# A change to a kernel

A Trainium2 kernel in raw Bass. Each change is traced through the code before it is run; then its result is given, and at the end why.

## The inputs

From the reference program:

~~~python
kernel_name = 'mk_early_fusion_d1_tok_img1024_r4_550f61'
~~~

The reference program's inputs, by name, type and shape:

~~~text
x: float32 [16, 3, 256, 256]
txt: float32 [16, 128, 256]
L0_tok_scharr: float32 [2, 1, 3, 3]
L0_attn_qkv_w: float32 [768, 256]
L0_attn_qkv_b: float32 [768]
L0_attn_proj_w: float32 [256, 256]
L0_attn_proj_b: float32 [256]
L0_ffn_gate_w: float32 [8, 256]
L0_ffn_gate_b: float32 [8]
L0_ffn_w1: float32 [8, 256, 352]
L0_ffn_b1: float32 [8, 352]
L0_ffn_w3: float32 [8, 256, 352]
L0_ffn_b3: float32 [8, 352]
L0_ffn_w2: float32 [8, 352, 256]
L0_ffn_b2: float32 [8, 256]
L0_ffn_sw1: float32 [256, 352]
L0_ffn_sb1: float32 [352]
L0_ffn_sw3: float32 [256, 352]
L0_ffn_sb3: float32 [352]
L0_ffn_sw2: float32 [352, 256]
L0_ffn_sb2: float32 [256]
~~~

## The kernel

This version passes the check below. Parts that the changes do not touch are left out, as marked.

~~~python
from contextlib import ExitStack
import concourse.bass as bass
from concourse import mybir
F32 = mybir.dt.float32
F16 = mybir.dt.float16
U32 = mybir.dt.uint32
I32 = mybir.dt.int32
ALU = mybir.AluOpType
ACT = mybir.ActivationFunctionType
AX = mybir.AxisListType.X
P = 128
IMG = 256
C = 256
KC = C // P
HEADS, HD = 16, 16
QUADS, G = 4, 4
WINDOW = 64
SCALE = HD ** -0.5
# ... lines 19 to 30 left out
BLK = 8
ORDER = (2, 3, 1, 0)
# ... lines 33 to 37 left out
def need(eng, sem, value):
    if not (isinstance(value, int) and value <= 0):
        eng.wait_ge(sem, value)
def program(nc, x, txt, scharr, qkv_w, qkv_b, proj_w, proj_b, gate_w, gate_b, w1, b1, w3, b3, w2, b2,
            sw1, sb1, sw3, sb3, sw2, sb2, k_ident, k_sel, k_own_dx, k_mask_a, k_mask_t, k_aug_k, k_turn_c,
            k_parity, k_before, k_tri, k_ebase, k_tile, out):
# ... lines 44 to 47 left out
    N = T * P
# ... lines 49 to 56 left out
    with ExitStack() as ctx:
        def sb(name, shape, dt=F32):
            return ctx.enter_context(nc.sbuf_tensor(name, shape, dt))
        ps = ctx.enter_context(nc.psum_tensor("ps", [P, 8, 512], F32))
        before = sb("before", [P, E, E])
# ... lines 62 to 82 left out
        tile_cum = sb("tile_cum", [1, E])
        tile_red = sb("tile_red", [1, 4, NT])
        tile_tab = sb("tile_tab", [1, 2, NT], I32)
        w1_h = sb("w1_h", [P, EA, KC, HID], F16)
        w1_l = sb("w1_l", [P, EA, KC, HID], F16)
        w3_h = sb("w3_h", [P, EA, KC, HID], F16)
        w3_l = sb("w3_l", [P, EA, KC, HID], F16)
        w2_h = sb("w2_h", [P, EA, HC, C], F16)
        w2_l = sb("w2_l", [P, EA, HC, C], F16)
        with ExitStack() as pa:
            def sa(name, shape, dt=F32):
                return pa.enter_context(nc.sbuf_tensor(name, shape, dt))
            stage = sa("stage", [P, 2 * NW + HC * C])
            nat = stage[:, 0:8 * C].rearrange("p (j c) -> p j c", c=C)
# ... lines 97 to 103 stand in the diff
            taps = sa("taps", [P, 6])
            conv_h = sa("conv_h", [P, 2, 32], F16)
            conv_l = sa("conv_l", [P, 2, 32], F16)
            strip = sa("strip", [P, 2, BLK, IMG], F16)
            bq4 = sa("bq4", [P, 6])
            bv = sa("bv", [P, C])
            pb = sa("pb", [P, C])
            gb = sa("gb", [P, E])
            qkvT_h = sa("qkvT_h", [P, KC, 3 * C], F16)
            qkvT_l = sa("qkvT_l", [P, KC, 3 * C], F16)
            projT_h = sa("projT_h", [P, KC, C], F16)
            projT_l = sa("projT_l", [P, KC, C], F16)
            gateT_h = sa("gateT_h", [P, KC, E], F16)
            gateT_l = sa("gateT_l", [P, KC, E], F16)
# ... lines 118 to 131 left out
            q_n = sa("q_n", [P, 2, N], F16)
            q_h = sa("q_h", [P, 2, 2, N], F16)
            q_l = sa("q_l", [P, 2, N], F16)
            k_h = sa("k_h", [P, 2, N], F16)
            k_l = sa("k_l", [P, 2, N], F16)
            v_pad = sa("v_pad", [P, T, HEADS, 2 * HD])
# ... lines 138 to 142 left out
            mx = sa("mx", [P, 2, T, P], F16)
            k_a = sa("k_a", [P, QUADS, N], F16)
            aug_r = sa("aug_r", [P, N], F16)
            prob = sa("prob", [P, 2, G, N])
            flat = prob[:, :, :, :].rearrange("p a g n -> p (a g n)")
# ... lines 148 to 184 left out
            xe_h = se("xe_h", [P, 2, KC, TW], F16)
            xe_l = se("xe_l", [P, 2, KC, TW], F16)
            yo = se("yo", [P, 2, 2, C])
            x2c = se("x2c", [P, 2, 2, KC, N], F16)
            h1c = se("h1c", [P, 2, T, C])
            yg = se("yg", [P, 2, T, 2, C])
            idxc = se("idxc", [P, 2, T, 2], U32)
            acc = se("acc", [P, 2, T, C])
            u3 = se("u3", [P, 2, N])
            prd = se("prd", [P, 2, N])
            hs = se("hs", [P, 2, N])
            hT_h = se("hT_h", [P, 2, HC, N], F16)
            hT_l = se("hT_l", [P, 2, HC, N], F16)
        s = {n: ctx.enter_context(nc.semaphore(n)) for n in (
# ... lines 199 to 205 stand in the diff
            "total", "padidx", "padsc", "tab", "tabc",
            "xg0", "xg1", "xT3", "xeh", "xel", "up", "u3", "prod", "silu", "hl", "yps", "yo", "st0", "st1",
            "cx0", "cx1", "ch0", "ch1", "idxc", "g0", "g1", "cup", "cu3", "cprod", "csilu", "chl", "cyps", "gated", "bgated",
            "cacc", "cfirst", "cdone", "co0", "co1")}
        N_CONST, N_CONST2 = 5, 8
        def mm3(out_ap, lh, ll, rh, rl, start, stop):
            nc.tensor.matmul(out_ap, lh, rh, start=start, stop=False)
            nc.tensor.matmul(out_ap, lh, rl, start=False, stop=False)
            return nc.tensor.matmul(out_ap, ll, rh, start=False, stop=stop)
        def row(v):
            return v.rearrange("(a n) -> a n", a=1)
        def rows_of(c):
            return P if c < HC - 1 else HLAST
        def bank_tiles(k):
            return ps[:, FB + k, :].rearrange("p (t d) -> p t d", t=2) if k == 0 else ps[:, FB + 1:FB + 2, 0:C]
        def own_half(v):
            return bass.AP(tensor=v.tensor, offset=v.offset, ap=[v.ap[0], v.ap[1], [4 * HD, HEADS // 2], [3 * HD, 2], [1, HD]])
# ... lines 223 to 230 left out
        def groups(eng, count, body, per=2, value=None):
            def group(j, end):
                seen = {}
                def read(at):
                    if at not in seen:
                        seen[at] = value(j + at)
                    return seen[at]
# ... lines 238 to 246 left out
        def _(sp):
# ... lines 248 to 259 left out
            def strips(n):
                sp.wait_ge(s["gray_st"], 64 + 32 * n + 32)
                for a in range(2):
                    for dx in range(3):
                        line = gray_d[a, 0:DXR, dx:dx + IMG]
                        src = bass.AP(tensor=line.tensor, offset=line.offset, ap=[line.ap[0], [32 * (IMG + 2), BLK], [1, IMG]])
                        sp.dma_start(strip[DXR * dx:DXR * (dx + 1), a], src).then_inc(s["strip"], 16)
            load_x(0)
            sp.dma_start(filt[:, :, :].rearrange("p j n -> p (j n)"), scharr.rearrange("a b c d -> b (a c d)").to_broadcast([P, 18])).then_inc(s["consts_f"], 16)
            for dst, src in ((sel, k_sel), (own_dx, k_own_dx)):
                sp.dma_start(dst[:], src).then_inc(s["consts_f"], 16)
# ... lines 271 to 274 left out
            sp.dma_start(nat[:, 0:6, :], qkv_w.rearrange("(j p) c -> p j c", p=P)).then_inc(s["nat_in"], 16)
            sp.dma_start(ident[:], k_ident).then_inc(s["nat_in"], 16)
            sp.dma_start(nat[:, 6:8, :], proj_w.rearrange("(j p) c -> p j c", p=P)).then_inc(s["nat_in"], 16)
            sp.dma_start(gate_n[:, :], gate_w).then_inc(s["nat_in"], 16)
            sp.dma_start(rows_qb[:, :], qkv_b.rearrange("(j p) -> j p", p=P)).then_inc(s["nat_in"], 16)
            sp.wait_ge(s["pads"], 2)
            for dst, be, bs in ((rows_b1, b1, sb1), (rows_b3, b3, sb3)):
                f = dst[:, :, :].rearrange("e c p -> e (c p)")
                sp.dma_start(f[0:E, 0:HID], be).then_inc(s["rb_in"], 16)
                sp.dma_start(f[E:EA, 0:HID], row(bs)).then_inc(s["rb_in"], 16)
            gray_out(0)
            load_x(1)
            load_txt(0)
# ... lines 288 to 294 stand in the diff
            for dst, src in ((before, k_before), (tri, k_tri), (ebase, k_ebase), (tile_no, k_tile)):
                sp.dma_start(dst[:], src).then_inc(s["consts2"], 16)
            sp.wait_ge(s["strip"], 96)
            gray_out(1)
            sp.wait_ge(s["conv"], 2)
            strips(1)
            def store(n):
                need(sp, s["h1s"], n + 1)
                sp.dma_start(h1_d[n], h1[:, :, :]).then_inc(s["h1_out"], 16)
                need(sp, s["x2l"], n + 1)
                sp.dma_start(x2_d[n], x2[:, :, :, :]).then_inc(s["x2_out"], 16)
            def swap(n, ch):
                sp.wait_ge(s["sum"], 4 * n + 2 * ch + 2)
                need(sp, s["lnd"], 2 * n + ch)
                need(sp, s["aof"], 2 * n + ch)
                for g in range(G):
                    lo, hi = slice(32 * g, 32 * g + HD), slice(32 * g + HD, 32 * g + 2 * HD)
# ... lines 312 to 322 stand in the diff
                    gray_out(i + 2)
# ... lines 324 to 331 stand in the diff
            def rows(dram, r):
                return dram[bass.ds(r, TW), :].rearrange("(t p) d -> p t d", p=P)
            sp.wait_ge(s["total"], 1)
            sp.wait_ge(s["scat"], 96 * B)
            sp.wait_ge(s["x2_out"], 16 * B)
            sp.wait_ge(s["h1_out"], 16 * B)
            sp.wait_ge(s["padidx"], 1)
            for e in range(E):
                behind = sp.value_load(pad_row[0:1, e:e + 1], min_val=0, max_val=E * REGION - TW)
                sp.dma_start(rows(xs_d, behind), zrow[:, :].rearrange("p (a c) -> p a c", a=1).to_broadcast([P, 2, C])).then_inc(s["padsc"], 16)
            sp.wait_ge(s["padsc"], 16 * E)
            sp.wait_ge(s["tab"], 1)
            def load_tile(j, par, used):
# ... lines 345 to 375 left out
        def _(pe):
# ... lines 377 to 403 left out
            def turn_rows(src, sem):
                for k in range(KC):
                    for t in range(T):
                        last = nc.tensor.transpose(ps[:, FB + k, t * P:(t + 1) * P], src[:, t, k * P:(k + 1) * P], ident[:, :])
                last.then_inc(sem, 1)
            def qk(n, c):
                for k in range(KC):
                    w = slice(c * P, (c + 1) * P)
                    last = mm3(ps[:, FB + (c < 2), 0:N], qkvT_h[:, k, w], qkvT_l[:, k, w], xT_h[:, k, :], xT_l[:, k, :],
                               k == 0, k == KC - 1)
                last.then_inc(s["qk"], 1)
            def by_rows(lh, ll, rh, rl, sem, tiles=range(T)):
                for t in tiles:
                    for k in range(KC):
                        r = slice(t * P, (t + 1) * P)
                        last = mm3(ps[:, FB + t // 2, (t % 2) * C:(t % 2 + 1) * C], lh[:, k, r], ll[:, k, r],
                                   rh[:, k], rl[:, k], k == 0, k == KC - 1)
                if t == T - 1:
                    last.then_inc(sem, 1)
# ... lines 423 to 429 stand in the diff
                                     start=False, stop=False, skip_group_check=True)
                for t in range(T):
                    for f in range(2):
                        n0 = t * P + HALF * f
                        lo = max(0, n0 - WINDOW)
                        for g in ORDER:
                            r = slice(32 * g, 32 * g + 32)
                            last = nc.tensor.matmul(ps[HALF * f:HALF * (f + 1), g, (t + 1) * P - (n0 + HALF - lo):(t + 1) * P], q_h[r, pr, c, n0:n0 + HALF],
                                                    k_h[r, c, lo:n0 + HALF], start=False, stop=True, skip_group_check=True)
                last.then_inc(s["smax"], 1)
            def masks(heads):
                for g in heads:
                    nc.tensor.matmul(ps[:, g, 0:N], ident_h[:, :], mask_t[:, :].rearrange("p (a w) -> p a w", a=1).to_broadcast([P, T, P]),
                                     start=True, stop=False, skip_group_check=True)
            def masks_and_turn(n, q):
                pe.wait_ge(s["mx"], 8 * n + 2 * q + 1)
                masks((2, 3))
                pe.wait_ge(s["mx"], 8 * n + 2 * q + 2)
                masks((0, 1))
                for t in range(T):
                    last = nc.tensor.matmul(ps[:, t, N:512], mx[:, q % 2, t, :], ident_h[:, :], start=False, stop=True, skip_group_check=True)
                last.then_inc(s["mxT"], 1)
# ... lines 452 to 458 stand in the diff
                            m0 = j * P + HALF * f
                            w = min(P, N - m0)
                            km, qn = slice(m0, m0 + HALF), slice(m0, m0 + w)
                            for g in ORDER:
                                r = slice(32 * g, 32 * g + 32)
                                kk, qq = ((k_h[r, c, km], q_h[r, pr, c, qn]), (k_l[r, c, km], q_h[r, pr, c, qn]), (k_a[r, q, km], aug_r[r, qn]))[step]
                                last = nc.tensor.matmul(ps[HALF * f:HALF * (f + 1), g, j * P:j * P + w], kk, qq, start=False, stop=step == 2,
                                                        skip_group_check=True)
# ... lines 467 to 473 stand in the diff
                        w = min(P, N - m0)
                        for g in range(G):
                            last = nc.tensor.matmul(ps[32 * g:32 * g + 32, 4 + f, m0:m0 + w], v_pad[HALF * f:HALF * (f + 1), j, head_of(q, g), :],
                                                    prob[HALF * f:HALF * (f + 1), q % 2, g, j * P:j * P + w], start=True, stop=True,
                                                    skip_group_check=True)
                last.then_inc(s["av"], 1)
            def gate(n):
                for t in range(T):
                    for k in range(KC):
                        r = slice(t * P, (t + 1) * P)
                        last = mm3(ps[:, FB + 1, C + t * E:C + (t + 1) * E], x2[:, 0, k, r], x2[:, 1, k, r], gateT_h[:, k, :], gateT_l[:, k, :],
                                   k == 0, k == KC - 1)
                last.then_inc(s["lg"], 1)
# ... lines 487 to 498 left out
                turn_rows(xn1, s["xT"])
            def value(tiles):
                by_rows(xT_h, xT_l, qkvT_h[:, :, 2 * C:], qkvT_l[:, :, 2 * C:], s["vps"], tiles)
            def tail_logits(n):
                pe.wait_ge(s["x2l"], n + 1)
                gate(n)
            conv(0, 0)
            conv(0, 1)
            pe.wait_ge(s["edge"], 2)
            front_x(0)
            pe.wait_ge(s["xTl"], 1)
            qk(0, 2)
            qk(0, 0)
            pe.wait_ge(s["k_lo"], 1)
# ... lines 513 to 519 stand in the diff
                smax(i, 0)
                if back1:
                    attend(i - 1, 3)
                pe.wait_ge(s["k_lo"], 2 * i + 2)
                pe.wait_ge(s["q_lo"], 2 * i + 2)
                value(range(2))
                masks_and_turn(i, 0)
                value(range(2, T))
                scores(i, 0)
                pe.wait_ge(s["vaug"], 2 * i + 2)
                if back2:
                    position(i - 2)
                if not last:
                    conv(i + 1, 0)
                smax(i, 1)
                attend(i, 0)
                if back2:
                    pe.wait_ge(s["pp"], i - 1)
                if not last:
                    conv(i + 1, 1)
                masks_and_turn(i, 1)
                scores(i, 1)
                if not last:
                    pe.wait_ge(s["edge"], 2 * i + 4)
# ... lines 544 to 550 stand in the diff
                    pe.wait_ge(s["h1"], 2 * i)
                if not last:
                    front_x(i + 1)
                masks_and_turn(i, 2)
                scores(i, 2)
                if not last:
                    pe.wait_ge(s["xTl"], i + 2)
                    qk(i + 1, 2)
                    qk(i + 1, 0)
                smax(i, 3)
                attend(i, 2)
                if not last:
                    pe.wait_ge(s["k_lo"], 2 * i + 3)
                    pe.wait_ge(s["q_lo"], 2 * i + 3)
                if back1:
                    pe.wait_ge(s["xn2"], i)
                    turn_rows(xn2[:, 1 - par], s["xT2"])
                masks_and_turn(i, 3)
                scores(i, 3)
                if back1:
                    tail_logits(i - 1)
                if not last:
                    qk(i + 1, 3)
                if back1:
# ... lines 575 to 581 stand in the diff
            pe.wait_ge(s["pp"], B - 1)
            pe.wait_ge(s["aol"], 2 * B)
            by_rows(aoT_h, aoT_l, projT_h, projT_l, s["pj"])
            pe.wait_ge(s["h1"], 2 * B)
            pe.wait_ge(s["xn2"], B)
            turn_rows(xn2[:, (B - 1) % 2], s["xT2"])
            tail_logits(B - 1)
            pe.wait_ge(s["lgs"], B)
            position(B - 1)
            pe.wait_ge(s["pp"], B)
            nc.tensor.matmul(ps[:, 0, 0:E], tri[:, 1, :], counts[:, :], start=True, stop=True).then_inc(s["total"], 1)
            pe.wait_ge(s["tab"], 1)
            pe.wait_ge(s["w_lo"], 4 * EA)
            def turn_tile(n, par, nth):
# ... lines 596 to 611 left out
            def down(n, par, t, e, names):
                for c in range(HC):
                    m = rows_of(c)
                    r = slice(t * P, (t + 1) * P)
# ... lines 616 to 663 left out
        def _(act):
# ... lines 665 to 674 left out
            for j in range(8):
                for k in range(KC):
                    at = j * KC + k
                    dst = qkvT_h[:, k, j * P:(j + 1) * P] if j < 6 else projT_h[:, k, (j - 6) * P:(j - 5) * P]
                    nc.scalar.mul(dst, ps[:, at // 4, P * (at % 4):P * (at % 4 + 1)], SCALE if j < 2 else 1.0)
# ... lines 680 to 685 left out
            def root(n, k):
# ... lines 687 to 691 left out
                nc.scalar.activation(rstd[:, k, :], lnv[:, k, :], ACT.Exp, scale=-0.5).then_inc(s["rst" + tag], 1)
            def norm_rows(n, k, src, dst, done):
                act.wait_ge(s["nmr" + str(k + 1)], n + 1)
                for t in range(T):
                    last = nc.scalar.activation(dst[:, t, :], src[:, t, :], ACT.Identity, scale=nwt[:, k, t:t + 1], bias=nmr[:, k, t:t + 1])
                last.then_inc(done, 1)
            def norm1_rows(n):
                need(act, s["xT"], n)
                norm_rows(n, 0, h, xn1, s["xn1"])
            def norm2_rows(n, par):
                need(act, s["scat"], 96 * n - 96)
                norm_rows(n, 1, h1, xn2[:, par], s["xn2"])
            def xt_high(n):
                act.wait_ge(s["xT"], n + 1)
                need(act, s["vps"], n)
# ... lines 707 to 731 stand in the diff
                nc.scalar.copy(sums[:, q % 2, :], ps[:, 4, 0:N]).then_inc(s["low"], 1)
            def row_sums(n, ch):
                act.wait_ge(s["swap"], 256 * (2 * n + ch + 1))
                need(act, s["aof"], 2 * n + ch)
                nc.scalar.activation(rd[:, :], den[:, :], ACT.Ln).then_inc(s["lnd"], 1)
                act.wait_ge(s["lnd"], 2 * n + ch + 1)
                nc.scalar.activation(rd[:, :], rd[:, :], ACT.Exp, scale=-1.0).then_inc(s["rd"], 1)
            def ao_high(n, ch):
                act.wait_ge(s["aof"], 2 * n + ch + 1)
                need(act, s["pj"], n)
                nc.scalar.copy(aoT_h[:, ch, :], aof[:, :]).then_inc(s["aoh"], 1)
            def x2_high(n):
                act.wait_ge(s["xT2"], n + 1)
                need(act, s["x2_out"], 16 * n)
                nc.scalar.copy(x2[:, 0], ps[:, FB:FB + 2, 0:N]).then_inc(s["x2h"], 1)
            def gate_exp(n):
                act.wait_ge(s["lgs"], n + 1)
                nc.scalar.activation(rex[:, :, :], lgs[:, :, :], ACT.Exp).then_inc(s["rexp"], 1)
            gray_high(1)
            root(0, 0)
            norm1_rows(0)
            xt_high(0)
# ... lines 754 to 766 stand in the diff
                low_part(i, 0)
                if back1:
                    row_sums(i - 1, 1)
                if back1:
                    ao_high(i - 1, 1)
                softmax_exp(i, 1)
                if not last:
                    root(i + 1, 0)
                if after_next(i):
                    gray_high(i + 2)
                if not last:
                    norm1_rows(i + 1)
                low_part(i, 1)
                if not last:
                    xt_high(i + 1)
                softmax_exp(i, 2)
                if back1:
                    root(i - 1, 1)
                if not last:
                    k_out(i + 1, 0)
                if back1:
# ... lines 788 to 797 stand in the diff
                softmax_exp(i, 3)
                ao_high(i, 0)
                if back1:
                    gate_exp(i - 1)
            images(act, body)
            low_part(B - 1, 3)
            row_sums(B - 1, 1)
            ao_high(B - 1, 1)
            root(B - 1, 1)
            norm2_rows(B - 1, 1)
            x2_high(B - 1)
            gate_exp(B - 1)
            act.wait_ge(s["tab"], 1)
            def up_bias(n, par, c, e, width, nm):
# ... lines 812 to 856 left out
        def _(dve):
# ... lines 858 to 866 left out
            nc.vector.scalar_tensor_tensor(gray, gray, GRAY_R, xin[:, :, 1], ALU.mult, ALU.add).then_inc(s["gsum0"], 1)
            dve.wait_ge(s["gsum0"], 1)
            nc.vector.scalar_tensor_tensor(gray, xin[:, :, 2], GRAY_B, gray, ALU.mult, ALU.add).then_inc(s["gray"], 1)
# ... lines 870 to 876 left out
            link(nc.vector.tensor_reduce(taps[:, :], tap_f[:, :, :], AX, ALU.add))
            link(nc.vector.tensor_scalar(taps[:, :], taps[:, :], 0.5 * GRAY_W[1], None, ALU.mult))
            for q in range(2):
                link(nc.vector.tensor_scalar(conv_f[:, q, :], sel[:, 0, :], taps[:, 3 * q:3 * q + 1], None, ALU.mult))
                for dy in (1, 2):
                    link(nc.vector.scalar_tensor_tensor(conv_f[:, q, :], sel[:, dy, :], taps[:, 3 * q + dy:3 * q + dy + 1], conv_f[:, q, :], ALU.mult, ALU.add))
# ... lines 883 to 887 left out
            for j in range(8):
                for k in range(KC):
                    at = j * KC + k
                    w = slice(j * P, (j + 1) * P) if j < 6 else slice((j - 6) * P, (j - 5) * P)
                    lo, hi = (qkvT_l, qkvT_h) if j < 6 else (projT_l, projT_h)
                    ins = nc.vector.scalar_tensor_tensor(lo[:, k, w], ps[:, at // 4, P * (at % 4):P * (at % 4 + 1)], SCALE if j < 2 else 1.0,
# ... lines 894 to 897 left out
            def edge_sum(n, f):
# ... lines 899 to 901 left out
                nc.vector.tensor_reduce(h[:, f, :], ps[:, FB + f, :].rearrange("p (q w) -> p w q", q=2), AX, ALU.add, apply_absolute_value=True
                                        ).then_inc(s["edge"], 1)
            def norm_stats(n, k, src):
                tag = str(k + 1)
                need(dve, s["var" + tag], n)
                for t in range(T):
                    ins = nc.vector.bn_stats(stats[:, k, t, :], src[:, t, :])
# ... lines 909 to 914 left out
            def norm_scale(n, k):
# ... lines 916 to 920 left out
                nc.vector.scalar_tensor_tensor(nwt[:, k, :], mv[:, k, :, 1], eps[:, 0:1], nwt[:, k, :], ALU.add, ALU.mult).then_inc(s["nwt" + tag], 1)
                dve.wait_ge(s["nwt" + tag], 3 * n + 2)
                nc.vector.tensor_scalar(nwt[:, k, :], nwt[:, k, :], -0.5, 1.5, ALU.mult, ALU.add).then_inc(s["nwt" + tag], 1)
# ... lines 924 to 934 left out
            def v_out(n):
                dve.wait_ge(s["vps"], n + 1)
                need(dve, s["av"], 4 * n)
                for k, (t0, t1) in enumerate(((0, 2), (2, T))):
                    nc.vector.tensor_tensor(own_half(v_pad[:, t0:t1]), bank_tiles(k).rearrange("p t (a r d) -> p t a r d", a=HEADS // 2, r=2),
                                            bv[:, :].rearrange("p (b a r d) -> p b a r d", b=1, a=HEADS // 2, r=2).to_broadcast(
                                                [P, t1 - t0, HEADS // 2, 2, HD]),
                                            ALU.add).then_inc(s["vaug"], 1)
            def q_low(n, c):
                dve.wait_ge(s["q_ev"], 2 * n + c + 1)
                nc.vector.scalar_tensor_tensor(q_l[:, c, :], ps[:, FB + 1, 0:N], bq4[:, c:c + 1], q_n[:, c, :],
                                               ALU.add, ALU.subtract).then_inc(s["q_lo"], 1)
            def k_low(n, c):
                dve.wait_ge(s["k_hi"], 2 * n + c + 1)
                need(dve, s["st"], 4 * n + 2 * c - 2)
                nc.vector.scalar_tensor_tensor(k_l[:, c, :], ps[:, FB, 0:N], bq4[:, 2 + c:3 + c], k_h[:, c, :],
                                               ALU.add, ALU.subtract).then_inc(s["k_lo"], 1)
            def row_max(n, q):
                need(dve, s["mxT"], 4 * n + q - 1)
                pr = q % 2
                col = HD * (1 - pr)
                dve.wait_ge(s["smax"], 4 * n + q + 1)
                for g in (2, 0):
                    nc.vector.tensor_reduce(mx[:, pr].rearrange("p t (g r) -> p g t r", g=G)[:, g:g + 2, :, col],
                                            ps[:, g:g + 2, 0:N].rearrange("p g (t w) -> p g t w", t=T), AX, ALU.max).then_inc(s["mx"], 1)
            def augment(n, q):
                dve.wait_ge(s["mxT"], 4 * n + q + 1)
                dve.wait_ge(s["q_lo"], 2 * n + q // 2 + 1)
                need(dve, s["st"], 4 * n + q)
                nc.vector.scalar_tensor_tensor(aug_r[:, :].rearrange("p (t w) -> p t w", t=T), q_l[:, q // 2, :].rearrange("p (t w) -> p t w", t=T),
                                               parity[:, q % 2:q % 2 + 1], ps[:, 0:T, N:512], ALU.mult, ALU.subtract).then_inc(s["aug"], 1)
            def total(n, q):
                dve.wait_ge(s["low"], 4 * n + q + 1)
                nc.vector.tensor_tensor(sums[:, q % 2, HALF:N], ps[:, 5, HALF:N], sums[:, q % 2, HALF:N], ALU.add).then_inc(s["sum"], 1)
# ... lines 969 to 972 left out
            def residual(n, par):
# ... lines 974 to 976 left out
                for k, (t0, t1) in enumerate(((0, 2), (2, T))):
                    nc.vector.tensor_tensor(h1[:, t0:t1, :], bank_tiles(k), hp[:, par, t0:t1, :], ALU.add).then_inc(s["h1"], 1)
# ... lines 979 to 1000 left out
            def route_scores(n):
                then = routing(n, 1)
                dve.wait_ge(s["rexp"], n + 1)
                then(nc.vector.tensor_reduce(rsum[:, :], rex[:, :, :], AX, ALU.add))
                then(nc.vector.reciprocal(rinv[:, :], rsum[:, :]))
                then(nc.vector.tensor_tensor(score[:, :, :], rex[:, :, :], per_tile(rinv[:, :], E), ALU.mult))
                then(nc.vector.tensor_tensor(biased[:, :, :], score[:, :, :], gb[:, :].rearrange("p (a e) -> p a e", a=1).to_broadcast([P, T, E]), ALU.add))
                for t in range(T):
                    bi = biased[:, t, :]
                    other = bi.rearrange("p (a e) -> p a e", a=1).to_broadcast([P, E, E])
                    own = bi.rearrange("p (e a) -> p e a", a=1).to_broadcast([P, E, E])
                    nc.vector.tensor_tensor(cmp1[:, t], other, own, ALU.is_gt)
                    ins = nc.vector.tensor_tensor(cmp2[:, t], other, own, ALU.is_equal)
                then(ins)
            def route_choice(n):
# ... lines 1016 to 1018 left out
                then(nc.vector.tensor_tensor(cmp1[:, :, :, :], cmp1[:, :, :, :], cmp2[:, :, :, :], ALU.add))
                then(nc.vector.tensor_reduce(rank[:, :, :], cmp1[:, :, :, :], AX, ALU.add))
# ... lines 1021 to 1025 left out
                then(nc.vector.tensor_reduce(wts[:, bass.ds(n * T, T), :] if not isinstance(n, int) else wts[:, n * T:(n + 1) * T, :],
                                             pickw[:, :, :, :], AX, ALU.add))
# ... lines 1028 to 1035 left out
            def slots(n):
                then = placing(n, 0)
                dve.wait_ge(s["pos"], n + 1)
                then(nc.vector.tensor_tensor(slot[:, :, :], ps[:, FB + 1, N:N + T * E].rearrange("p (t e) -> p t e", t=T),
                                             ebase[:, :].rearrange("p (a e) -> p a e", a=1).to_broadcast([P, T, E]), ALU.add))
                nc.vector.tensor_tensor(pickw[:, :, 0, :], pick[:, :, 0, :], slot[:, :, :], ALU.mult)
                nc.vector.tensor_tensor(pickw[:, :, 1, :], pick[:, :, 1, :], slot[:, :, :], ALU.mult)
                then(nc.vector.tensor_reduce(chosen_n[:, :], chosen[:, :, :].rearrange("p t e -> p e t"), AX, ALU.add))
                nc.vector.tensor_tensor(counts[:, :], counts[:, :], chosen_n[:, :], ALU.add).then_inc(s["pp"], 1)
            def places(n):
                then = placing(n, 2)
                then(nc.vector.tensor_reduce(slot_f[:, :, :], pickw[:, :, :, :], AX, ALU.add))
# ... lines 1048 to 1051 left out
            dve.wait_ge(s["vz"], 1)
# ... lines 1053 to 1058 left out
            dve.wait_ge(s["consts"], 16 * N_CONST)
# ... lines 1060 to 1125 left out
            nc.vector.tensor_tensor(pad_row[:, :], ps[0:1, 0, 0:E], ebase[0:1, :], ALU.add).then_inc(s["padidx"], 1)
            shift_by = TW.bit_length() - 1
            link(nc.vector.tensor_scalar(tile_i[:, :], tot, float(TW - 1), None, ALU.add))
# ... lines 1129 to 1131 left out
            for e in range(1, E):
                link(nc.vector.tensor_tensor(tile_cum[:, e:e + 1], tile_cum[:, e - 1:e], tile_f[0:1, e:e + 1], ALU.add))
# ... lines 1134 to 1138 left out
            link(nc.vector.tensor_reduce(tile_red[:, 0, :], tile_cmp[:, :, :], AX, ALU.add))
            link(nc.vector.tensor_reduce(tile_red[:, 1, :], tile_mul[:, :, :], AX, ALU.add))
# ... lines 1141 to 1146 left out
            link(nc.vector.tensor_tensor(tile_red[:, 3, :], tile_red[:, 3, :], tile_red[:, 1, :], ALU.add))
# ... lines 1148 to 1150 left out
            link(nc.vector.tensor_scalar(back[:, :], tile_f[:, :], float(TW), float(-REGION), ALU.mult, ALU.add))
# ... lines 1152 to 1154 left out
            link(nc.vector.tensor_reduce(place[:, :, :], moved[:, :, :, :].rearrange("p e n k -> p n k e"), AX, ALU.add))
            link(nc.vector.tensor_copy(dest[:, :, :], place[:, :, :]))
            def times(n, par, c, e, width, nm):
# ... lines 1158 to 1163 left out
                nc.vector.scalar_tensor_tensor(prd[0:m, o, 0:width], ps[0:m, 2 * o + 1, 0:width], bias, u3[0:m, o, 0:width],
                                               ALU.add, ALU.mult).then_inc(s[nm + "prod"], 1)
# ... lines 1166 to 1175 left out
            def tile_out(n, par, t, e):
                dve.wait_ge(s["yps"], 2 * n + t + 1)
                if t == 0 and not (isinstance(n, int) and n < 2):
                    dve.wait_ge(s[f"st{par}"], in_slot(n - 2, par))
                nc.vector.tensor_tensor(yo[:, par, t, :], ps[:, 4 + t, 0:C], b2b[:, bass.ds(e, 1), :].rearrange("p a n -> p (a n)"),
                                        ALU.add).then_inc(s["yo"], 1)
# ... lines 1182 to 1217 left out
            def body_c(n, par, last):
                for t in range(T):
# ... lines 1220 to 1226 left out
                    nc.vector.tensor_tensor(acc[:, par, t, :], ps[:, 4 + t, 0:C], h1c[:, par, t, :], ALU.add).then_inc(s["cacc"], 1)
# ... lines 1228 to 1231 left out
                for k in range(2):
                    for t in range(T):
                        w = wts[:, bass.ds(n * T + t, 1), k] if not isinstance(n, int) else wts[:, n * T + t:n * T + t + 1, k]
                        ins = nc.vector.scalar_tensor_tensor(acc[:, par, t, :], yg[:, par, t, k, :], w, acc[:, par, t, :], ALU.mult, ALU.add)
                    if k == 0:
                        ins.then_inc(s["cfirst"], 1)
                        dve.wait_ge(s["cfirst"], n + 1)
                ins.then_inc(s["cdone"], 1)
                if not (isinstance(n, int) and n + 2 >= B):
                    fetch_idx(n + 2, par)
            groups(dve, B, body_c)
        @block.gpsimd
        def _(pool):
            gates = []
            def gate():
# ... lines 1247 to 1252 stand in the diff
                gate()
                nc.gpsimd.tensor_scalar(gray, gray, GRAY_R, None, ALU.mult)
                nc.gpsimd.tensor_scalar(xin[:, :, 2], xin[:, :, 2], GRAY_B, None, ALU.mult).then_inc(s["gsum"], 1)
                pool.wait_ge(s["gsum"], 2 * n - 1)
# ... lines 1257 to 1266 stand in the diff
                need(pool, s["h1"], 2 * n - 2)
                nc.gpsimd.tensor_tensor(hp[:, par], h[:, :, :], pb[:, :].rearrange("p (a c) -> p a c", a=1).to_broadcast([P, T, C]),
                                        ALU.add).then_inc(s["hp"], 1)
            def shared_bias(n):
                pool.wait_ge(s["xn2"], n + 1)
                nc.gpsimd.tensor_tensor(h1[:, :, :], h1[:, :, :], sb2b[:, :].rearrange("p (a c) -> p a c", a=1).to_broadcast([P, T, C]),
                                        ALU.add).then_inc(s["h1s"], 1)
            def ao_low(n, ch):
                pool.wait_ge(s["aoh"], 2 * n + ch + 1)
                need(pool, s["pj"], n)
                nc.gpsimd.tensor_tensor(aoT_l[:, ch, :], aof[:, :], aoT_h[:, ch, :], ALU.subtract).then_inc(s["aol"], 1)
            def gray_low(n):
                pool.wait_ge(s["gray_hi"], n + 1)
                nc.gpsimd.tensor_tensor(gray_hl[:, 1, :, 1:IMG + 1], gray, gray_hl[:, 0, :, 1:IMG + 1], ALU.subtract).then_inc(s["gray_lo"], 1)
# ... lines 1281 to 1287 left out
            def weights_in(e):
                a1, a3, a2 = (sw1, sw3, sw2) if e == E else (w1[e], w3[e], w2[e])
                d = stage
                for dst, hi, src in ((d[:, 0:NW].rearrange("p (k n) -> p k n", k=KC), w1_h[:, e], a1.rearrange("(k p) n -> p k n", p=P)),
# ... lines 1292 to 1294 left out
                    pool.dma_start(dst, src).then_inc(s["w_in"], 16)
                    pool.dma_start(hi, src).then_inc(s["w_in"], 16)
            def weights_split(e, nth, half):
                d = stage
                if half == 0:
                    pool.wait_ge(s["w_in"], 128 * (nth + 1))
                    for w_h, w_l, at in ((w1_h, w1_l, 0), (w3_h, w3_l, NW)):
                        nc.gpsimd.tensor_tensor(w_l[:, e], d[:, at:at + NW].rearrange("p (k n) -> p k n", k=KC), w_h[:, e], ALU.subtract
                                                ).then_inc(s["w_lo"], 1)
                else:
                    nc.gpsimd.tensor_tensor(w2_l[:, e, 0:2], d[:, 2 * NW:2 * NW + 2 * C].rearrange("p (k n) -> p k n", k=2), w2_h[:, e, 0:2], ALU.subtract
                                            ).then_inc(s["w_lo"], 1)
                    nc.gpsimd.tensor_tensor(w2_l[0:HLAST, e, 2], d[0:HLAST, 2 * NW + 2 * C:2 * NW + 3 * C], w2_h[0:HLAST, e, 2], ALU.subtract
                                            ).then_inc(s["w_lo"], 1)
# ... lines 1309 to 1315 stand in the diff
                    ao_low(i - 1, 1)
                if e is not None:
                    weights_split(e, e + 1, 1)
                    if e + 1 < E:
                        weights_in(e + 1)
                if after_next(i):
                    to_gray(i + 2)
                if not last:
                    plus_bias(i + 1, 1 - par)
                if after_next(i):
                    gray_low(i + 2)
                if back2:
                    scatter(i - 2, par)
# ... lines 1329 to 1336 stand in the diff
            pool.wait_ge(s["setup_t"], 1)
            weights_in(E)
# ... lines 1339 to 1345 stand in the diff
            for i in range(B):
                body(i, i % 2, i >= 1, i >= 2, i == B - 1, i if i < E else None)
            ao_low(B - 1, 1)
            scatter(B - 2, 0)
            shared_bias(B - 1)
            scatter(B - 1, 1)
            pool.wait_ge(s["tab"], 1)
            def body_b(j, par, last):
                pool.wait_ge(s["yo"], 2 * j + 2)
                need(pool, s["bgated"], j)
                gate().then_inc(s["bgated"], 1)
                pool.dma_start(ys_d[bass.ds(j * TW, TW), :].rearrange("(t p) d -> p t d", p=P), yo[:, par]).then_inc(s[f"st{par}"], 16)
            groups(pool, NT, body_b)
# ... lines 1359 to 1378 left out
def shape_constants(B, T, E):
# ... lines 1380 to 1408 left out
    aug_k = np.zeros((p, QUADS, T * p), np.float16)
    turn_c = np.zeros((p, 2, T, p), np.float16)
    m = np.arange(T * p)
    for g in range(G):
        for q in range(QUADS):
            r = 32 * g + HD * (1 - q % 2)
            sl = slopes[head_of(q, g)]
            aug_k[r, q] = 1
            for j, a in enumerate(parts(sl * m)):
                aug_k[r + 1 + j, q] = a
            for j, a in enumerate(parts(-sl * np.ones(1))):
                aug_k[r + 4 + j, q] = a
        for pr in range(2):
            r = 32 * g + HD * (1 - pr)
            turn_c[:, pr, :, r + 1:r + 4] = -1
            turn_c[:, pr, :, r + 4:r + 7] = -m.reshape(T, p).T[:, :, None]
    par = ((i[:, None] // HD) % 2 == np.arange(2)[None, :]).astype(np.float32)
    before = np.broadcast_to((np.arange(E)[None, :] < np.arange(E)[:, None]).astype(np.float32), (p, E, E)).copy()
# ... lines 1427 to 1432 left out
    return [("ident", eye), ("sel", sel), ("own_dx", own_dx), ("mask_a", mask_a), ("mask_t", mask_t), ("aug_k", aug_k),
            ("turn_c", turn_c), ("parity", par), ("before", before), ("tri", tri), ("ebase", ebase), ("tile", tile)]
# ... lines 1435 to 1451 left out
~~~

## The check

Each version is built for the chip and then run in the instruction-level simulator with its race detector on. The run must end, and the outputs must be finite and agree with the reference within bounds. A version can fail by a data race, a semaphore race, a deadlock, NaN or inf, wrong values, a read of memory that it has not written, or a refusal by the build. The simulator fills memory that was never written with NaN and refuses most reads of bytes that still belong to an earlier tile. The race detector takes semaphore waits and drains, with what follows from them, as order. Queue order serves between TensorE's matmuls and transposes, except in the row-tile case below; on another engine it does not order a compute instruction's write after an earlier compute instruction's read, whatever the distance. It also counts as data races, when nothing orders them, two engines on one PSUM bank and 32-partition quadrant, reads included; two matmuls from different row tiles of one tiling mode into one bank and quadrant; and two Pool instructions in which different Q7 cores both read or both write the same 16 partitions, the cores being counted from each operand's start partition. A wait on an engine's compute instruction covers its earlier compute instructions. Most reads of SBUF or PSUM bytes last written under another tensor's name are refused, padding included.

## Change 1, to the kernel above

~~~diff
--- before.py
+++ after.py
@@ -97,7 +97,6 @@
             ident_h = sa("ident_h", [P, P], F16)
             mask_a = sa("mask_a", [P, HEADS, 2, P], F16)
             mask_t = sa("mask_t", [P, P], F16)
-            aug_k = sa("aug_k", [P, QUADS, N], F16)
             parity = sa("parity", [P, 2])
             filt = sa("filt", [P, 6, 3])
             own_dx = sa("own_dx", [P, 3])
@@ -199,7 +198,7 @@
             "consts", "consts2", "consts_f", "nat_in", "rb_in", "pads", "ones", "ident_h", "setup_t", "setup_h", "setup_l",
             "bias_done", "filt_done", "chain", "w_in", "w_hi", "w_lo",
             "x_in", "txt_in", "gsum", "gsum0", "gray", "gray_hi", "gray_lo", "gray_z", "gray_st", "strip", "conv", "edge", "hp", "var1", "rst1", "xn1", "xT", "xTh", "xTl",
-            "qk", "q_ev", "vps", "vaug", "q_hi", "k_hi", "q_lo", "k_lo", "k_m", "k_au", "smax", "mx", "mxT", "low", "sum", "swap", "aug", "st", "exp", "av",
+            "qk", "q_ev", "vps", "vaug", "k_hi", "q_lo", "k_lo", "k_au0", "k_au1", "q_hi0", "q_hi1", "smax", "mx", "mxT", "low", "sum", "swap", "aug", "st", "exp", "av",
             "vz", "nwt1", "nwt2", "nws1", "nws2", "nmr1", "nmr2", "lnv1", "lnv2", "lnd", "rd", "aof", "aoh", "aol", "pj", "h1", "var2", "rst2", "xn2", "xT2", "x2h", "x2l",
             "lg", "lgs", "rexp", "chosen", "pos", "rt", "pp", "idx", "h1s", "h1_out", "x2_out", "scat",
             "stat1", "stat2",
@@ -288,7 +287,7 @@
             for dst, src in ((mask_a, k_mask_a), (mask_t, k_mask_t)):
                 sp.dma_start(dst[:], src).then_inc(s["consts"], 16)
             strips(0)
-            for dst, src in ((parity, k_parity), (aug_k, k_aug_k), (mx, k_turn_c)):
+            for dst, src in ((parity, k_parity), (k_a, k_aug_k), (mx, k_turn_c)):
                 sp.dma_start(dst[:], src).then_inc(s["consts"], 16)
             for dst, src in ((bv, row(qkv_b[2 * C:3 * C])), (pb, row(proj_b)), (sb2b, row(sb2)), (gb, row(gate_b))):
                 sp.dma_start(dst[:, :], src.to_broadcast([P, src.shape[1]])).then_inc(s["consts2"], 16)
@@ -312,11 +311,23 @@
                     for dst, src in ((den[lo, :], sums[hi, 0, :]), (den[hi, :], sums[lo, 1, :]),
                                      (num[lo, :], sums[lo, 0, :]), (num[hi, :], sums[hi, 1, :])):
                         sp.dma_start(dst, src).then_inc(s["swap"], 16)
+            def halves(n, c):
+                sp.wait_ge(s["q_ev"], 2 * n + c + 1)
+                for pr in range(2):
+                    for g in range(G):
+                        own = slice(32 * g + HD * pr, 32 * g + HD * (pr + 1))
+                        sp.dma_start(q_h[own, pr, c, :], q_n[own, c, :]).then_inc(s[f"q_hi{c}"], 16)
+                sp.wait_ge(s["k_hi"], 2 * n + c + 1)
+                for pr in range(2):
+                    for g in range(G):
+                        own = slice(32 * g + HD * pr, 32 * g + HD * (pr + 1))
+                        sp.dma_start(k_a[own, 2 * c + pr, :], k_h[own, c, :]).then_inc(s[f"k_au{c}"], 16)
             def body(i, par, back1, back2, last):
                 if not last:
                     load_txt(i + 1)
                 if after_next(i):
                     load_x(i + 2)
+                halves(i, 1)
                 if back1:
                     swap(i - 1, 1)
                 if after_next(i):
@@ -324,8 +335,13 @@
                 swap(i, 0)
                 if after_next(i):
                     strips(i + 2)
+                if not last:
+                    halves(i + 1, 0)
                 if back1:
                     store(i - 1)
+            sp.wait_ge(s["vz"], 2)
+            sp.wait_ge(s["consts"], 16 * N_CONST)
+            halves(0, 0)
             images(sp, body)
             swap(B - 1, 1)
             store(B - 1)
@@ -423,7 +439,7 @@
             def smax(n, q):
                 c, pr = q // 2, q % 2
                 for at, g in enumerate(ORDER):
-                    need(pe, s["exp"], 16 * n + 4 * q - 3 + at)
+                    need(pe, s["exp"], 8 * n + 2 * q - 1 + at // 2)
                     nc.tensor.matmul(ps[:, g, 0:P], ident_h[:, :], mask_a[:, head_of(q, g), 0, :], start=True, stop=False, skip_group_check=True)
                     nc.tensor.matmul(ps[:, g, P:N], ident_h[:, :],
                                      mask_a[:, head_of(q, g), 1, :].rearrange("p (a w) -> p a w", a=1).to_broadcast([P, T - 1, P]),
@@ -452,7 +468,7 @@
             def scores(n, q):
                 c, pr = q // 2, q % 2
                 pe.wait_ge(s["aug"], 4 * n + q + 1)
-                pe.wait_ge(s["k_au"], 2 * n + c + 1)
+                pe.wait_ge(s[f"k_au{c}"], 128 * (n + 1))
                 for step in range(3):
                     for j in range(T):
                         for f in range(2):
@@ -467,7 +483,7 @@
                 last.then_inc(s["st"], 1)
             def attend(n, q):
                 need(pe, s["sum"], 4 * n + q)
-                pe.wait_ge(s["exp"], 16 * n + 4 * q + G)
+                pe.wait_ge(s["exp"], 8 * n + 2 * q + 2)
                 for j in range(T):
                     for f in range(2):
                         m0 = j * P + HALF * f
@@ -513,7 +529,7 @@
             pe.wait_ge(s["q_lo"], 1)
             qk(0, 3)
             qk(0, 1)
-            pe.wait_ge(s["q_hi"], 2)
+            pe.wait_ge(s["q_hi0"], 128)
             pe.wait_ge(s["consts"], 16 * N_CONST)
             pe.wait_ge(s["consts2"], 16 * N_CONST2)
             def body(i, par, back1, back2, last):
@@ -544,7 +560,7 @@
                 if back1:
                     pe.wait_ge(s["aol"], 2 * i)
                     by_rows(aoT_h, aoT_l, projT_h, projT_l, s["pj"])
-                pe.wait_ge(s["q_hi"], 4 * i + 4)
+                pe.wait_ge(s["q_hi1"], 128 * (i + 1))
                 smax(i, 2)
                 attend(i, 1)
                 if back1:
@@ -575,7 +591,7 @@
                     pe.wait_ge(s["lgs"], i)
                 if not last:
                     qk(i + 1, 1)
-                    pe.wait_ge(s["q_hi"], 4 * i + 6)
+                    pe.wait_ge(s["q_hi0"], 128 * (i + 2))
             images(pe, body)
             attend(B - 1, 3)
             position(B - 2)
@@ -707,25 +723,18 @@
                 nc.scalar.copy(xT_h[:, :, :], ps[:, FB:FB + 2, 0:N]).then_inc(s["xTh"], 1)
             def k_out(n, c):
                 act.wait_ge(s["qk"], 4 * n + 2 * c + 1)
+                need(act, s[f"k_au{c}"], 128 * n)
                 nc.scalar.activation(k_h[:, c, :], ps[:, FB, 0:N], ACT.Identity, bias=bq4[:, 2 + c:3 + c]).then_inc(s["k_hi"], 1)
             def q_out(n, c):
                 act.wait_ge(s["qk"], 4 * n + 2 * c + 2)
                 need(act, s["q_lo"], 2 * n + c - 1)
+                need(act, s[f"q_hi{c}"], 128 * n)
                 nc.scalar.activation(q_n[:, c, :], ps[:, FB + 1, 0:N], ACT.Identity, bias=bq4[:, c:c + 1]).then_inc(s["q_ev"], 1)
-            def q_high(n, c):
-                act.wait_ge(s["q_ev"], 2 * n + c + 1)
-                for pr in range(2):
-                    nc.scalar.activation(q_h[:, pr, c], q_n[:, c, :], ACT.Copy, scale=parity[:, pr:pr + 1]).then_inc(s["q_hi"], 1)
-            def k_mask(n, c):
-                act.wait_ge(s["k_hi"], 2 * n + c + 1)
-                for pr in range(2):
-                    last = nc.scalar.activation(k_a[:, 2 * c + pr, :], k_h[:, c, :], ACT.Copy, scale=parity[:, pr:pr + 1])
-                last.then_inc(s["k_m"], 1)
             def softmax_exp(n, q):
                 act.wait_ge(s["st"], 4 * n + q + 1)
                 need(act, s["av"], 4 * n + q - 1)
-                for g in ORDER:
-                    nc.scalar.activation(prob[:, q % 2, g, :], ps[:, g, 0:N], ACT.Exp).then_inc(s["exp"], 1)
+                for g in (2, 0):
+                    nc.scalar.activation(prob[:, q % 2, g:g + 2, :], ps[:, g:g + 2, 0:N], ACT.Exp).then_inc(s["exp"], 1)
             def low_part(n, q):
                 act.wait_ge(s["av"], 4 * n + q + 1)
                 need(act, s["swap"], 256 * (2 * n + q // 2))
@@ -754,13 +763,9 @@
             act.wait_ge(s["consts"], 16 * N_CONST)
             k_out(0, 0)
             q_out(0, 0)
-            q_high(0, 0)
-            k_mask(0, 0)
             def body(i, par, back1, back2, last):
                 k_out(i, 1)
                 q_out(i, 1)
-                q_high(i, 1)
-                k_mask(i, 1)
                 if back1:
                     low_part(i - 1, 3)
                 softmax_exp(i, 0)
@@ -788,10 +793,7 @@
                     norm2_rows(i - 1, 1 - par)
                 if not last:
                     q_out(i + 1, 0)
-                    q_high(i + 1, 0)
                 row_sums(i, 0)
-                if not last:
-                    k_mask(i + 1, 0)
                 low_part(i, 2)
                 if back1:
                     x2_high(i - 1)
@@ -1247,6 +1249,7 @@
                 gates.append(len(gates))
                 return nc.gpsimd.tensor_tensor(one_p[:, gates[-1]:gates[-1] + 1], zero[:, :], zero[:, :], ALU.add)
             nc.gpsimd.memset(v_pad[:, :, :, :], 1.0).then_inc(s["vz"], 1)
+            nc.gpsimd.memset(q_h[:, :, :, :], 0.0).then_inc(s["vz"], 1)
             pool.wait_ge(s["ones"], 1)
             def to_gray(n):
                 pool.wait_ge(s["x_in"], 32 * n + 32)
@@ -1257,10 +1260,6 @@
                 nc.gpsimd.tensor_tensor(gray, gray, xin[:, :, 1], ALU.add).then_inc(s["gsum"], 1)
                 pool.wait_ge(s["gsum"], 2 * n)
                 nc.gpsimd.tensor_tensor(gray, gray, xin[:, :, 2], ALU.add).then_inc(s["gray"], 1)
-            def k_aug(n, c):
-                pool.wait_ge(s["k_m"], 2 * n + c + 1)
-                nc.gpsimd.tensor_tensor(k_a[:, 2 * c:2 * c + 2, :], k_a[:, 2 * c:2 * c + 2, :], aug_k[:, 2 * c:2 * c + 2, :], ALU.add
-                                        ).then_inc(s["k_au"], 1)
             def plus_bias(n, par):
                 pool.wait_ge(s["edge"], 2 * n + 2)
                 pool.wait_ge(s["txt_in"], 16 * n + 16)
@@ -1309,7 +1308,6 @@
                     pool.wait_ge(s["w_lo"], 4 * (nth + 1))
             PP_ = 4
             def body(i, par, back1, back2, last, e):
-                k_aug(i, 1)
                 if e is not None:
                     weights_split(e, e + 1, 0)
                 if back1:
@@ -1329,8 +1327,6 @@
                 ao_low(i, 0)
                 if back1:
                     shared_bias(i - 1)
-                if not last:
-                    k_aug(i + 1, 0)
             gray_low(0)
             to_gray(1)
             gray_low(1)
@@ -1339,7 +1335,6 @@
             pool.wait_ge(s["consts2"], 16 * N_CONST2)
             pool.wait_ge(s["consts"], 16 * N_CONST)
             plus_bias(0, 0)
-            k_aug(0, 0)
             weights_split(E, 0, 0)
             weights_split(E, 0, 1)
             weights_in(0)
~~~

### Trace

1. The diff in order:
   - `aug_k` goes.
   - Semaphores `q_hi`, `k_m` and `k_au` become `q_hi0`, `q_hi1`, `k_au0` and `k_au1`.
   - The constant DMA now targets `k_a`.
   - SP gets `halves`, at `(0,0)`, `(i,1)` and `(i+1,0)`, and waits `vz` 2 and `consts`.
   - PE waits are renumbered for `exp`, `k_au*` and `q_hi*`.
   - `k_out` and `q_out` gain needs.
   - `q_high` and `k_mask` go.
   - `softmax_exp` handles two PSUM banks per instruction.
   - Pool memsets `q_h` and loses `k_aug`.

2. Contents of `k_a`. The constants occupy rows `r = 32*g + HD*(1 - q%2)` onward, at offsets 0 to 6. With q = 2c+pr, the DMA writes partitions 32g+16pr to 32g+16pr+15. For g=0, q=0 the DMA fills 0-15 and the constants lie at 16-22; for q=1 it fills 16-31 and the constants lie at 0-6. The old form added `k_h*parity` to `aug_k`, and `par` is 1 where (p//16)%2 == pr, so the values match. Every remaining row comes from the `np.zeros` table. Shape and dtype equal those of the old `aug_k`, and the DMA list still has five `consts` entries (mask_a, mask_t, parity, k_a, mx), so `16*N_CONST` = 80 is exact.

3. Contents of `q_h`. Does anyone write the foreign half? `memset(q_h, 0.0).then_inc(s["vz"])` is Pool's second `vz` increment, and SP waits `vz` 2 before `halves(0, 0)`. Later DMAs touch own halves only, so the zeros stay. DVE's `vz` 1 is met by the first Pool increment, the `v_pad` memset, as both come from one engine in order. PE reads after `q_hi0` 128, which follows SP's wait.

4. DMA legality. Source `q_n[own, c, :]` and destination `q_h[own, pr, c, :]` are both [16, N] F16, stepping partitions in dim 0 only. No cast is involved, so HWDGE serves. The same holds for `k_a`. Each call issues 2*4 DMAs of 16 on each of its two semaphores, which is 128 per image and c on each.

5. Could these semaphores be met by mixed increments? For `q_hi0`, image 1's DMAs start after `q_ev` 3, posted by `q_out(1,0)`, which needs `q_hi0` 128. Image n waits for 128n. The k side is the same: `k_out(n,c)` needs `k_au{c}` 128n before posting the `k_hi` that SP awaits. Only one batch is in flight per semaphore. As the Trainium skill's DMA page says, only the full increment shows that the data landed; every wait here is for a full batch.

6. WAR on `k_h` and `q_n`. The new needs cover the DMA readers. DVE's readers are covered by `q_lo` 2n+c-1 and, for `k_h`, by PE's `k_lo` waits before the next `qk`. PE's reads of `k_h` finish by `st`, which ACT waits in `softmax_exp`.

7. WAR on `q_h` and `k_a`, which SP writes with no wait on `st`. For c=0, `halves(i+1,0)` waits `q_ev` 2i+3 and `k_hi` 2i+3. ACT issues `k_out(i+1,0)` and `q_out(i+1,0)` after `softmax_exp(i,2)`, which waited `st` 4i+3; scores(i,0) and scores(i,1) posted 4i+1 and 4i+2. For c=1, `halves(i,1)` follows `k_out(i,1)` and `q_out(i,1)`, behind `softmax_exp(i-1,3)` with `st` 4i. At i=0 nobody has read. The last image adds nothing new. All old reads precede the writes.

8. First reads by PE. smax(0,0) follows `q_hi0` 128. At the end of body i PE waits 128(i+2), which is image i+1's batch. smax(i,2) waits `q_hi1` 128(i+1). `scores` waits `k_au{c}` 128(n+1), for both q of a c. `k_l` and `k_h` are still guarded by the `k_lo` waits.

9. `exp` numbering. There are two increments per q and eight per image. `ORDER` is (2,3,1,0). At at=0,1 the need is 8n+2q-1, the previous quad's first instruction, which read banks 2,3. At at=2,3 it is 8n+2q, the second, for banks 1,0. For n=0, q=1 the values are 1 and 2; for n=1, q=0 they are 7 and 8. `attend` waits 8n+2q+2: for (0,0) that is 2, both done. The input `ps[:, g:g+2, 0:N]` is [P,2,N] and below 4K elements; `prob[:, q%2, g:g+2, :]` matches it. No PE write to a bank overlaps ACT's read of it, since PE awaits the pair.

10. Does SP deadlock? In body i, `halves(i,1)` needs `qk(i,3)` and `qk(i,1)`, issued by PE at the end of body i-1 (the prelude for i=0), and ACT's first two instructions of body i. Their new needs are `q_hi1` and `k_au1` 128i, from SP body i-1. PE's end of body i-1 waits `q_hi0` 128(i+1), from `halves(i,0)` in SP body i-1, which needs only `q_out(i,0)` in ACT body i-1. Nothing there depends on SP body i.

11. `halves(i+1,0)` comes after `swap(i,0)` and `strips(i+2)` and before `store(i-1)`. Does `q_out(i+1,0)` need `store(i-1)`? ACT's preceding `norm2_rows(i-1)` needs `scat` for earlier images only; `x2_high(i-1)` needs `x2_out` 16(i-1), which is stores up to i-2, from SP body i-1. PE's `by_rows` for i-1 needs `aol` 2i, fed by `swap(i-1,1)` earlier in SP body i. No cycle appears. The first `halves(0,0)` needs edge 2 and `xTl` 1, fed by `strips(0)` and `load_txt(0)` issued earlier. Some wait lines of `load_x` and `gray_out` are left out, but they sit ahead of the DMAs in the same relation to ACT as before.

12. Waits removed on Pool: `k_m` gave it ACT's position. `plus_bias` has `h1` 2n-2 for `hp`; `ao_low` has `pj` and `aoh`; `gray_low` has `gray_hi`; `shared_bias` has `xn2`; `weights_in` follows the `w_lo` wait. Each stands on its own. `scatter`'s lines are left out.

13. Waits removed on ACT: `q_ev` and `k_hi` on itself. They protected the reads of `q_n` and `k_h` that are gone. `prob` reuse keeps its `av` need, and its own earlier write is ordered through PE. DVE's `q_low(n+1,c)` over `augment`'s read of `q_l` is ordered by aug, scores, `st`, ACT, `q_ev`.

14. Reuse of the phase region: the last DMAs on `q_h` and `k_a` are awaited by PE before the last smax and scores, and `tab` follows from `total`. SBUF shrinks by `aug_k`; one semaphore is added net.

15. Weighing: no fault was found. The riskiest new access is the DMA write of `k_a` and `q_h` for the next image without a wait on `st`; it is closed by `act.wait_ge(s["st"], 4 * n + q + 1)` ahead of `k_out` and `q_out` on ACT. The forecast is a pass, with a small residue for the left-out lines.

Verdict before the run: it passes the check (chance of passing: 86 in 100).

### Result

The version passed the check.

## Why change 1 passed

A near version failed with a semaphore race:

~~~text
SemaphoreRace: SP (I-138) increments semaphore 140:q_hi from 128 to 144 and is not ordered after PE (I-2035)'s wait for it >= 128, which can be met by SP (I-114) (incremented it to 16), SP (I-115) (incremented it to 32), SP (I-116) (incremented it to 48), SP (I-117) (incremented it to 64), SP (I-118) (incremented it to 80), SP (I-119) (incremented it to 96), SP (I-120) (incremented it to 112), SP (I-121) (incremented it to 128) and also by SP (I-115) (incremented it to 32), SP (I-116) (incremented it to 48), SP (I-117) (incremented it to 64), SP (I-118) (incremented it to 80), SP (I-119) (incremented it to 96), SP (I-120) (incremented it to 112), SP (I-121) (incremented it to 128) and this u [cut]
~~~

From that version to this one:

~~~diff
--- before.py
+++ after.py
@@ -199,5 +199,5 @@
             "bias_done", "filt_done", "chain", "w_in", "w_hi", "w_lo",
             "x_in", "txt_in", "gsum", "gsum0", "gray", "gray_hi", "gray_lo", "gray_z", "gray_st", "strip", "conv", "edge", "hp", "var1", "rst1", "xn1", "xT", "xTh", "xTl",
-            "qk", "q_ev", "vps", "vaug", "q_hi", "k_hi", "q_lo", "k_lo", "k_au", "smax", "mx", "mxT", "low", "sum", "swap", "aug", "st", "exp", "av",
+            "qk", "q_ev", "vps", "vaug", "k_hi", "q_lo", "k_lo", "k_au0", "k_au1", "q_hi0", "q_hi1", "smax", "mx", "mxT", "low", "sum", "swap", "aug", "st", "exp", "av",
             "vz", "nwt1", "nwt2", "nws1", "nws2", "nmr1", "nmr2", "lnv1", "lnv2", "lnd", "rd", "aof", "aoh", "aol", "pj", "h1", "var2", "rst2", "xn2", "xT2", "x2h", "x2l",
             "lg", "lgs", "rexp", "chosen", "pos", "rt", "pp", "idx", "h1s", "h1_out", "x2_out", "scat",
@@ -317,10 +317,10 @@
                     for g in range(G):
                         own = slice(32 * g + HD * pr, 32 * g + HD * (pr + 1))
-                        sp.dma_start(q_h[own, pr, c, :], q_n[own, c, :]).then_inc(s["q_hi"], 16)
+                        sp.dma_start(q_h[own, pr, c, :], q_n[own, c, :]).then_inc(s[f"q_hi{c}"], 16)
                 sp.wait_ge(s["k_hi"], 2 * n + c + 1)
                 for pr in range(2):
                     for g in range(G):
                         own = slice(32 * g + HD * pr, 32 * g + HD * (pr + 1))
-                        sp.dma_start(k_a[own, 2 * c + pr, :], k_h[own, c, :]).then_inc(s["k_au"], 16)
+                        sp.dma_start(k_a[own, 2 * c + pr, :], k_h[own, c, :]).then_inc(s[f"k_au{c}"], 16)
             def body(i, par, back1, back2, last):
                 if not last:
@@ -469,5 +469,5 @@
                 c, pr = q // 2, q % 2
                 pe.wait_ge(s["aug"], 4 * n + q + 1)
-                pe.wait_ge(s["k_au"], 128 * (2 * n + c + 1))
+                pe.wait_ge(s[f"k_au{c}"], 128 * (n + 1))
                 for step in range(3):
                     for j in range(T):
@@ -530,5 +530,5 @@
             qk(0, 3)
             qk(0, 1)
-            pe.wait_ge(s["q_hi"], 128)
+            pe.wait_ge(s["q_hi0"], 128)
             pe.wait_ge(s["consts"], 16 * N_CONST)
             pe.wait_ge(s["consts2"], 16 * N_CONST2)
@@ -561,5 +561,5 @@
                     pe.wait_ge(s["aol"], 2 * i)
                     by_rows(aoT_h, aoT_l, projT_h, projT_l, s["pj"])
-                pe.wait_ge(s["q_hi"], 128 * (2 * i + 2))
+                pe.wait_ge(s["q_hi1"], 128 * (i + 1))
                 smax(i, 2)
                 attend(i, 1)
@@ -592,5 +592,5 @@
                 if not last:
                     qk(i + 1, 1)
-                    pe.wait_ge(s["q_hi"], 128 * (2 * i + 3))
+                    pe.wait_ge(s["q_hi0"], 128 * (i + 2))
             images(pe, body)
             attend(B - 1, 3)
@@ -724,10 +724,10 @@
             def k_out(n, c):
                 act.wait_ge(s["qk"], 4 * n + 2 * c + 1)
-                need(act, s["k_au"], 128 * (2 * n + c - 1))
+                need(act, s[f"k_au{c}"], 128 * n)
                 nc.scalar.activation(k_h[:, c, :], ps[:, FB, 0:N], ACT.Identity, bias=bq4[:, 2 + c:3 + c]).then_inc(s["k_hi"], 1)
             def q_out(n, c):
                 act.wait_ge(s["qk"], 4 * n + 2 * c + 2)
                 need(act, s["q_lo"], 2 * n + c - 1)
-                need(act, s["q_hi"], 128 * (2 * n + c - 1))
+                need(act, s[f"q_hi{c}"], 128 * n)
                 nc.scalar.activation(q_n[:, c, :], ps[:, FB + 1, 0:N], ACT.Identity, bias=bq4[:, c:c + 1]).then_inc(s["q_ev"], 1)
             def softmax_exp(n, q):
~~~

The easiest place to break was a completion semaphore shared by two DMA batches. Each `halves` call issues eight `q_h` DMAs of 16, so one batch is worth 128. Here the batch of `c` has its own `q_hi{c}`. `need(act, s[f"q_hi{c}"], 128 * n)` stands before the `q_ev` increment that SP awaits, so batch n+1 cannot start until batch n has landed. It also follows PE's wait, because `q_out(1, 0)` needs a `qk` that PE issues after `pe.wait_ge(s["q_hi0"], 128)`.

The near version put both `c` on one `q_hi`, with `need(act, s["q_hi"], 128 * (2 * n + c - 1))`. For `q_out(0, 1)` that value is 0, so nothing waits. `halves(0, 1)` could then issue while the eight DMAs SP I-114 to I-121 were still landing. The message shows this: SP I-138, likely its first DMA, is not ordered after PE I-2035's wait for 128, which a mixed set of increments can meet. `k_au` had the same lag and was split the same way; no message names it.

The rule comes from the message. The Trainium skill's DMA page agrees: two DMAs in flight on one semaphore can pass a wait before the first has fully landed, so PE could read stale `q_h` on a chip (not run).

The trace in hindsight. The forecast was right. Step 5 decided it: separate counts for each `c`, and the needs 128n ahead of `q_ev` and `k_hi`. It did not contrast this with one shared count, where `q_out(0, 1)` would need 0. Step 10 is false in "which needs only `q_out(i,0)`": in SP's order `halves(i, 0)` also stands behind `swap(i - 1, 0)`, which waits for `sum` 4i-2 (and needs `lnd` and `aof` 2i-2), and behind `strips`. The result shows no deadlock from that. These recounts hold: `exp` 7 and 8 for image 1's first quad, `st` 4i, constants at offsets 0 to 6, one semaphore more. Step 11 rested partly on left-out lines of `load_x` and `gray_out`, step 12 on left-out lines of `scatter`; the pass settles both for the simulator.

To carry over. When compute writes are replaced by batches of DMAs that count on a semaphore, check for each semaphore that the next batch's first DMA is ordered after the full count of the previous batch or after every wait for it, starting with the first image, where a lagging `need` falls to 0.
